# A change to a kernel

A Trainium2 kernel in Tile. Each change is traced through the code before it is run; then its result is given, and at the end why.

## The inputs

From the reference program:

~~~python
kernel_name = 'mk_macaron_d4_jaxref_r8_22bfd1'
~~~

The reference program's inputs, by name, type and shape:

~~~text
L0_attn_x: float32 [4, 1024, 128]
L0_attn_qkv_w: float32 [128, 384]
L0_attn_qkv_b: float32 [384]
L0_attn_out_w: float32 [128, 128]
L0_attn_out_b: float32 [128]
L0_attn_g_attn: float32 [128]
L0_attn_b_attn: float32 [128]
L0_attn_g1: float32 [128]
L0_attn_b1: float32 [128]
L0_attn_g2: float32 [128]
L0_attn_b2: float32 [128]
L0_attn_w_ctx: float32 [128, 128]
L0_attn_w_x: float32 [128, 128]
L0_attn_b_inl: float32 [128]
L0_attn_ff_w1: float32 [128, 512]
L0_attn_ff_b1: float32 [512]
L0_attn_ff_w2: float32 [512, 128]
L0_attn_ff_b2: float32 [128]
L0_ffn_w_gate: float32 [352, 128]
L0_ffn_w_up: float32 [352, 128]
L0_ffn_w_down: float32 [128, 352]
L1_attn_W_qkv: float32 [128, 384]
L1_attn_b_qkv: float32 [384]
L1_attn_W_out: float32 [128, 128]
L1_attn_b_out: float32 [128]
L1_ffn_gate_w: float32 [8, 128]
L1_ffn_gate_up_proj: float32 [8, 1024, 128]
L1_ffn_down_proj: float32 [8, 128, 512]
L2_attn_W_qkv: float32 [128, 384]
L2_attn_W_out: float32 [128, 128]
L2_ffn_shared_w1: float32 [512, 128]
L2_ffn_shared_w2: float32 [128, 512]
L2_ffn_experts_w1: float32 [8, 512, 128]
L2_ffn_experts_w2: float32 [8, 128, 512]
L2_ffn_gate_w: float32 [8, 128]
L3_attn_Wq: float32 [128, 128]
L3_attn_Wk: float32 [128, 128]
L3_attn_Wv: float32 [128, 128]
L3_attn_Wo: float32 [128, 128]
L3_ffn_w1_w: float32 [512, 128]
L3_ffn_w1_s: float32 [512]
L3_ffn_w2_w: float32 [512, 128]
L3_ffn_w2_s: float32 [512]
L3_ffn_h1_w: float32 [512, 512]
L3_ffn_h1_s: float32 [512]
L3_ffn_h2_w: float32 [512, 512]
L3_ffn_h2_s: float32 [512]
L3_ffn_w3_w: float32 [128, 512]
L3_ffn_w3_s: float32 [128]
~~~

## The kernel

This version passes the check below. Parts that the changes do not touch are left out, as marked.

~~~python
import math
from contextlib import ExitStack
import numpy as np
import concourse.bacc as bacc
import concourse.bass as bass
import concourse.tile as tile
from concourse import mybir
from concourse.bass_utils import run_bass_kernel_spmd
from concourse.masks import make_identity
F32 = mybir.dt.float32
I32 = mybir.dt.int32
BF16 = mybir.dt.bfloat16
# ... lines 13 to 17 left out
P = 128
B, S, D = 4, 1024, 128
H, HD = 16, 8
NG = 4
BLK = 512
TPB = BLK // P
NBLK = B * S // BLK
NT = S // P
# ... lines 26 to 28 left out
E = 8
FF = 512
NC = FF // P
TT = 512
NTT = (2 * B * S - E) // TT + E
CHUNK = 16
# ... lines 35 to 66 left out
        np.arange(0, HD, 2, dtype=np.float32) / np.float32(HD)
# ... lines 68 to 77 left out
def _layout(a):
# ... lines 79 to 110 left out
    o["gates"] = np.concatenate([a["L1_ffn_gate_w"].T, a["L2_ffn_gate_w"].T], 1)
    def experts(up, dn):
        rows = np.concatenate([up.transpose(0, 2, 1), down(dn).reshape(P, -1, FF).transpose(1, 0, 2)], 2)
        return rows.reshape(-1, rows.shape[-1])
    o["l1f_w"] = experts(a["L1_ffn_gate_up_proj"], a["L1_ffn_down_proj"])
    o["l2f_w"] = experts(a["L2_ffn_experts_w1"], a["L2_ffn_experts_w2"])
    o["l2s_w"] = experts(a["L2_ffn_shared_w1"][None], a["L2_ffn_shared_w2"][None])
    o["l2a_w"] = np.concatenate([a["L2_attn_W_qkv"], a["L2_attn_W_out"]], 1)
    o["rope"] = _rope_tables()
    o["l3a_w"] = np.concatenate([a[f"L3_attn_W{n}"].T for n in "qkvo"], 1)
    def wide(w):
        return w.reshape(w.shape[0], NC, P).transpose(2, 1, 0).reshape(P, -1)
# ... lines 123 to 132 left out
    o["l3f_s"] = np.concatenate(
        [_columns(a[f"L3_ffn_{n}_s"]) for n in ("w1", "w2", "h1", "h2", "w3")], 1
    )
    return {k: np.ascontiguousarray(v) for k, v in o.items()}
# ... lines 137 to 144 stand in the diff
    def __init__(self, ctx, tc, ins, out):
# ... lines 146 to 151 stand in the diff
        self.constants()
        self.load_x()
        self.load_weights()
        self.rows_in = tc.dram_tile([NTT * TT, D], F32, name="rows_in")
        self.rows_out = tc.dram_tile([NTT * TT, D], F32, name="rows_out")
        self.clear_rows()
    def big(self):
        return self.ps_big.tile([P, 2, BLK], F32, tag="big", name="big")
    def one(self, name="one"):
        return self.ps_one.tile([P, BLK], F32, tag="one", name=name)
    def acc(self):
        return self.one("acc")
    def tr(self):
        return self.one("tr")
    def constants(self):
        nc, c = self.nc, self.const
# ... lines 168 to 177 left out
        self.ones = c.tile([P, 1], F32, name="ones")
        nc.gpsimd.memset(self.ones, 1.0)
        self.below = c.tile([P, P], F32, name="below")
# ... lines 181 to 185 left out
        self.earlier = c.tile([P, P + E], F32, name="earlier")
        same, early = self.earlier[:, P:], self.earlier[:, :P].rearrange("p (t e) -> p t e", e=E)
# ... lines 188 to 199 left out
        self.tile_at, self.expert_at, self.lane = (
            c.tile([P, n], F32, name=name) for n, name in ((NTT, "tile_at"), (E, "expert_at"), (1, "lane"))
        )
        for t, step, up in ((self.tile_at, TT, 0), (self.expert_at, P, 0), (self.lane, 0, 1)):
            nc.gpsimd.iota(
                t, pattern=[[step, t.shape[-1]]], base=0, channel_multiplier=up,
# ... lines 206 to 221 left out
        self.order = c.tile([P, E], F32, name="order")
        nc.gpsimd.iota(
            self.order, pattern=[[-1, E]], base=E, channel_multiplier=0,
            allow_small_or_imprecise_dtypes=True,
        )
        self.neg_half = c.tile([P, TPB], F32, name="neg_half")
# ... lines 228 to 234 stand in the diff
        self.x = []
        for blk in range(NBLK):
            t = self.const.tile([P, TPB, D], F32, name=f"x{blk}", tag=f"x{blk}")
            self.nc.sync.dma_start(
                out=t,
                in_=self.ins["x"][blk * BLK : (blk + 1) * BLK, :].rearrange("(t p) d -> p t d", p=P),
            )
            self.x.append(t)
            if blk == 0:
                self.fp4_weights()
# ... lines 245 to 251 stand in the diff
        n = 16
        with self.tc.tile_pool(name="clear", bufs=1, side="right", reuse_waits="tile") as pool:
            zero = pool.tile([P, n * D], F32, name="zero")
            self.nc.gpsimd.memset(zero, 0.0)
            for at in range(0, NTT * TT, n * P):
                m = min(n, NTT * TT // P - at // P)
                self.nc.sync.dma_start(
                    out=self.rows_in[at : at + m * P, :].rearrange("(p k) d -> p (k d)", k=m), in_=zero[:, : m * D]
                )
    def bring(self, layer):
        side, names = WIDE[layer]
        stack = self.wide[layer] = ExitStack()
        pool = stack.enter_context(self.tc.tile_pool(name=layer, bufs=1, side=side, reuse_waits="tile"))
        for name in names:
            setattr(self, name, self.load(name, pool))
    def drop(self, layer):
        self.wide.pop(layer).close()
    def layernorm(self, dst, src):
        nc = self.nc
        st = self.small.tile([P, TPB, 6], F32, tag="ln_st", name="ln_st")
        mv = self.small.tile([P, TPB, 2], F32, tag="ln_mv", name="ln_mv")
        ve = self.small.tile([P, TPB], F32, tag="ln_ve", name="ln_ve")
        rs = self.small.tile([P, TPB], F32, tag="ln_rs", name="ln_rs")
        for i in range(TPB):
            nc.vector.bn_stats(st[:, i, :], src[:, i, :])
        for i in range(TPB):
            nc.vector.bn_aggr(mv[:, i, :], st[:, i, :])
        nc.vector.tensor_scalar(ve, mv[:, :, 1], LN_EPS, None, ALU.add)
        nc.gpsimd.tensor_tensor(rs, ve, self.neg_half, ALU.pow)
        for i in range(TPB):
            nc.vector.tensor_scalar(
                dst[:, i, :], src[:, i, :], mv[:, i, 0:1], rs[:, i : i + 1], ALU.subtract, ALU.mult
            )
    def transposed(self, tiles):
        ps = self.tr()
        for i, t in enumerate(tiles):
# ... lines 288 to 294 stand in the diff
        if dst is None:
            dst = pool.tile([P, BLK], F32, tag="xnT", name="xnT", bufs=2)
        self.nc.scalar.copy(dst, ps)
        return dst
    def residual(self, blk, yT, base=None):
        ps = self.transposed([yT[:, bass.ts(i, P)] for i in range(TPB)])
        x = self.x[blk]
        self.nc.vector.tensor_tensor(
            x, ps.rearrange("p (t d) -> p t d", d=D), x if base is None else base, ALU.add
        )
    def fp4(self, pool, src, p, n):
        nc, v = self.nc, self.nc.vector
        nb = n // FP4_BLOCK
        def t(tag, shape=(P, n)):
            return pool.tile(list(shape), F32, tag=f"fp4_{tag}{n}", name=f"fp4_{tag}")[:p]
        def blocks(a):
            return a.rearrange("p (b k) -> p b k", k=FP4_BLOCK)
        def spread(a):
            return a.unsqueeze(2).to_broadcast([p, nb, FP4_BLOCK])
        top, scale, half, inv = (t(x, (P, nb)) for x in ("top", "scale", "half", "inv"))
        y, a, w, q = (t(x) for x in "yawq")
        v.tensor_reduce(top, blocks(src), AX.X, ALU.max, apply_absolute_value=True)
        v.tensor_scalar(scale, top, 1.0 / 6.0, 1e-12, ALU.mult, ALU.max)
        v.reciprocal(inv, scale)
        v.tensor_scalar(half, scale, 0.5, None, ALU.mult)
        nc.gpsimd.tensor_tensor(blocks(y), blocks(src), spread(inv), ALU.mult)
# ... lines 321 to 334 left out
    def fp4_weights(self):
# ... lines 336 to 338 left out
        with self.tc.tile_pool(name="fp4w", bufs=1) as pool:
# ... lines 340 to 351 left out
    def l0_ffn(self, side):
        nc = self.nc
        with self.tc.tile_pool(name="l0f", bufs=2, side=side, reuse_waits="tile") as pool:
            for blk in range(NBLK):
                xn = pool.tile([P, TPB, D], F32, tag="xn", name="xn")
                self.layernorm(xn, self.x[blk])
                xq = self.fp4(pool, xn.rearrange("p t d -> p (t d)"), P, BLK)
                ps = self.transposed([xq[:, bass.ts(i, P)] for i in range(TPB)])
                xqT = pool.tile([P, BLK], F32, tag="xqT", name="xqT")
                nc.scalar.copy(xqT, ps)
                out = self.acc()
                for pair in range(TPB // 2):
                    h = pool.tile([P, 2, I0], F32, tag="h", name="h")
                    for i in range(2):
                        tok = bass.ts(2 * pair + i, P)
# ... lines 367 to 374 left out
                        nc.vector.tensor_tensor(h[:, i, :], sg, gu[:, 1, :I0], ALU.mult)
                    hq = self.fp4(pool, h.rearrange("p i f -> p (i f)"), P, 2 * I0)
                    for i in range(2):
                        ps = self.transposed([hq[:, i * I0 + c * C0 : i * I0 + (c + 1) * C0] for c in range(4)])
                        hqT = pool.tile([C0, 4, P], F32, tag="hqT", name="hqT")
                        nc.scalar.copy(hqT.rearrange("p c t -> p (c t)"), ps[:C0, :])
                        for c in range(4):
                            nc.tensor.matmul(
                                out[:, bass.ts(2 * pair + i, D)], lhsT=hqT[:, c, :], rhs=self.wdT[:, c, :],
                                start=c == 0, stop=c == 3,
# ... lines 385 to 390 stand in the diff
            self.nc.gpsimd.memset(t, 0.0)
        self.vas = [pool.tile([P, NT, VW], F32, tag=f"va{k}", name=f"va{k}", bufs=1) for k in range(2)]
        for t in self.vas:
            self.nc.gpsimd.memset(t, 1.0)
    def values(self, va, xnT, wv, bv):
        nc = self.nc
        for t4 in range(0, NT, TPB):
            ps = self.acc()
            for i in range(TPB):
                nc.tensor.matmul(
                    ps[:, bass.ts(i, D)], lhsT=xnT[:, bass.ts(t4 + i, P)], rhs=wv, start=True, stop=True
                )
            for i in range(TPB):
                nc.vector.tensor_tensor(
                    va[:, t4 + i, : H * (HD + 1)].rearrange("p (h d) -> p h d", d=HD + 1)[:, :, :HD],
                    ps[:, bass.ts(i, D)].rearrange("p (h d) -> p h d", d=HD),
                    bv.rearrange("p (h d) -> p h d", d=HD),
                    ALU.add,
                )
    def maxima(self, pool, out, mx, xnT, g, wqk, vecs, causal):
# ... lines 411 to 413 left out
        for half in range(S // BLK):
            cols = bass.ts(half, BLK)
# ... lines 416 to 423 left out
        for t in range(NT):
            n = (t + 1) * P if causal else S
            for c in range(0, n, BLK):
                w = min(n - c, BLK)
                diag = causal and c + w == n
                for pair in range(2):
                    heads = (2 * pair, 2 * pair + 1)
                    ps = self.big()
                    for j, i in enumerate(heads):
                        rows = slice(32 * i, 32 * i + 32)
# ... lines 434 to 447 left out
        first = TPB if causal else 0
        nc.vector.tensor_tensor(mx[:, first:, :, HD], part[:, first:, 0, :], part[:, first:, 1, :], ALU.min)
        qm = pool.tile([P, S], F32, tag="qm", name="qm", bufs=2)
        for half in range(S // BLK):
# ... lines 452 to 455 left out
    def weighted(self, pool, at, va, g, kT, qm, causal):
        nc = self.nc
        waiting = None
        for qb in range(S // BLK):
# ... lines 460 to 467 left out
            for kc in range(nk):
# ... lines 469 to 471 left out
                for pair in (1, 0):
                    for i in (2 * pair, 2 * pair + 1):
                        rows = slice(32 * i, 32 * i + 32)
# ... lines 475 to 505 left out
    def softmax_attention(self, pool, w, vecs, bv, causal, begin, end):
        wqk, wv = w[:, : 2 * H * 32], w[:, 2 * H * 32 : 2 * H * 32 + D]
        done, ats, steps, ends = {}, {}, 0, []
        def all_maxima():
            nonlocal steps
            for n in range(B * NG):
                b, g = divmod(n, NG)
                if g == 0:
                    xnT = begin(b)
                    self.values(self.vas[b % 2], xnT, wv, bv)
                    ats[b] = pool.tile([P, NT, D], F32, tag="at", name="at", bufs=2)
# ... lines 517 to 522 left out
        for n in range(B * NG):
# ... lines 524 to 527 left out
            kT, qm, _ = done.pop(n)
# ... lines 529 to 532 left out
            if g == NG - 1:
# ... lines 534 to 536 left out
                ends = [end(b, ats.pop(b))]
        for e in ends:
            for _ in e:
                pass
    def projected(self, pool, at, half, w, bias=None):
        nc = self.nc
        ps = self.transposed([at[:, half * TPB + i, :] for i in range(TPB)])
        aT = pool.tile([P, BLK], F32, tag="aT", name="aT", bufs=1)
        nc.scalar.copy(aT, ps)
        ps = self.acc()
        nc.tensor.matmul(ps, lhsT=w, rhs=aT, start=True, stop=True)
        yT = pool.tile([P, BLK], F32, tag="yT", name="yT", bufs=2)
        if bias is None:
            nc.scalar.copy(yT, ps)
# ... lines 551 to 553 left out
    def l1_attn(self, side):
        w, vecs = self.l1a_w, self.l1a_v
        with self.tc.tile_pool(name="l1a", bufs=2, side=side, reuse_waits="tile") as pool:
            self.attention_tiles(pool)
            def begin(b):
                xnT = pool.tile([P, S], F32, tag="xnT", name="xnT")
                for half in range(2):
                    self.normed(pool, 2 * b + half, xnT[:, bass.ts(half, BLK)])
                return xnT
            def end(b, at):
# ... lines 564 to 569 stand in the diff
        nc = self.nc
        w, vecs, w2 = self.l0a_w, self.l0a_v, self.l0a_w2
        at_col = iter(range(2 * NG, vecs.shape[1]))
        out_b, g_attn, b_attn, g1, b1, g2, b2, b_inl, ff_b2 = (
            vecs[:, c : c + 1] for c in (next(at_col) for _ in range(9))
        )
        ff_b1 = [vecs[:, c : c + 1] for c in at_col]
        w_ctx, w_x, ff_w1, ff_w2 = w2[:, :D], w2[:, D : 2 * D], w2[:, 2 * D : 2 * D + FF], w2[:, 2 * D + FF :]
        def affine(pool, z, g, b, dst=None, tag="lnT"):
            zn = pool.tile([P, TPB, D], F32, tag="zn", name="zn", bufs=2)
            self.layernorm(zn, z)
            ps = self.transposed([zn[:, i, :] for i in range(TPB)])
            if dst is None:
                dst = pool.tile([P, BLK], F32, tag=tag, name=tag, bufs=2)
            nc.vector.tensor_scalar(dst, ps, g, b, ALU.mult, ALU.add)
            return dst
        with self.tc.tile_pool(name="l0a", bufs=2, side=side, reuse_waits="tile") as pool:
            self.attention_tiles(pool)
            zs_of = {}
            def begin(b):
                xnT = pool.tile([P, S], F32, tag="xnT", name="xnT")
                zs_of[b] = []
                for half in range(2):
                    z = pool.tile([P, TPB, D], F32, tag="z", name="z", bufs=4)
                    self.layernorm(z, self.x[2 * b + half])
                    affine(pool, z, g_attn, b_attn, xnT[:, bass.ts(half, BLK)])
                    zs_of[b].append(z)
                return xnT
            def end(b, at):
                zs = zs_of.pop(b)
                ctxs, xss = [], []
                for half in range(2):
                    ctx = self.projected(pool, at, half, w[:, -D:], out_b)
# ... lines 603 to 609 left out
                for it in range(NUM_ITERS):
                    for half in range(2):
                        xs, vs = xss[half], vss[half]
# ... lines 613 to 622 left out
                        else:
                            nc.vector.tensor_tensor(u, u, vs, ALU.subtract)
                            nc.vector.scalar_tensor_tensor(vs, u, DT, vs, ALU.mult, ALU.add)
                        nc.vector.scalar_tensor_tensor(xs, vs, DT, xs, ALU.mult, ALU.add)
                        yield
                for half in range(2):
                    z = zs[half]
                    ps = self.transposed([xss[half][:, bass.ts(i, P)] for i in range(TPB)])
                    nc.vector.tensor_tensor(z, ps.rearrange("p (t d) -> p t d", d=D), z, ALU.add)
                    hT = affine(pool, z, g2, b2)
                    nc.gpsimd.tensor_tensor(z, z, self.x[2 * b + half], ALU.add)
                    gT = pool.tile([P, NC, BLK], F32, tag="gT", name="gT", bufs=1)
                    for pair in range(NC // 2):
                        ps = self.big()
                        for j in range(2):
                            nc.tensor.matmul(
                                ps[:, j, :], lhsT=ff_w1[:, bass.ts(2 * pair + j, P)], rhs=hT, start=True, stop=True
# ... lines 640 to 643 left out
                    ps = self.acc()
                    for c in range(NC):
                        nc.tensor.matmul(
                            ps, lhsT=ff_w2[:, bass.ts(c, D)], rhs=gT[:, c, :], start=c == 0, stop=c == NC - 1
                        )
                    yT = pool.tile([P, BLK], F32, tag="yT", name="yT", bufs=2)
                    nc.vector.tensor_scalar(yT, ps, ff_b2, None, ALU.add)
# ... lines 651 to 660 stand in the diff
        key = lg
        if not from_logits:
            top, total, key = t("top", (n,)), t("total", (n,)), t("probs", (n, E))
            v.tensor_reduce(top, lg, AX.X, ALU.max)
            v.tensor_tensor(key, lg, spread(top), ALU.subtract)
            nc.scalar.activation(key, key, AF.Exp)
            v.tensor_reduce(total, key, AX.X, ALU.add)
            v.reciprocal(total, total)
            v.tensor_tensor(key, key, spread(total), ALU.mult)
        def best(tag, key):
            m, mark, at = t(f"m{tag}", (n,)), t(f"mark{tag}", (n, E)), t(f"at{tag}", (n,))
            v.tensor_reduce(m, key, AX.X, ALU.max)
            v.tensor_tensor(mark, key, spread(m), ALU.is_equal)
            v.tensor_tensor(mark, mark, order, ALU.mult)
            v.tensor_reduce(at, mark, AX.X, ALU.max)
            v.tensor_tensor(mark, mark, spread(at), ALU.is_equal)
            return m, mark
        m1, mark1 = best(1, key)
# ... lines 679 to 685 stand in the diff
            v.tensor_scalar(w1, w2, 1.0, None, ALU.add)
            v.reciprocal(w1, w1)
            v.tensor_scalar(w1, w1, 0.5, None, ALU.mult)
            v.tensor_tensor(w2, w2, w1, ALU.mult)
        else:
            v.tensor_tensor(w2, m1, m2, ALU.add)
# ... lines 692 to 702 stand in the diff
            for key, m in (("left", E), ("end", E), ("total", 1), ("experts", NTT)):
                state[key] = t(key, (m,))
                nc.gpsimd.memset(state[key], 0.0)
        left, end, total, experts = (state[k] for k in ("left", "end", "total", "experts"))
# ... lines 707 to 721 stand in the diff
        v.tensor_tensor(new, count, left, ALU.subtract)
        v.tensor_scalar(new, new, 0.0, 1.0 / TT, ALU.max, ALU.mult)
        v.tensor_scalar(new, new, 0.5 - 0.5 / TT, WHOLE, ALU.add, ALU.add)
        v.tensor_scalar(new, new, WHOLE, float(TT), ALU.subtract, ALU.mult)
        before = t("before", (E, E))
        v.tensor_tensor(before, self.less, spread(new, E), ALU.mult)
        v.tensor_reduce(at, before, AX.X, ALU.add)
        v.tensor_scalar(at, at, total, None, ALU.add)
        v.tensor_tensor(to, at, new, ALU.add)
        jump, shift = (t(x, (E,)) for x in ("jump", "shift"))
        v.tensor_tensor(jump, at, end, ALU.subtract)
        v.tensor_tensor(shift, end, left, ALU.subtract)
        row = t("row", (n, E))
        v.tensor_tensor(row, rank, spread(left), ALU.is_ge)
# ... lines 736 to 742 stand in the diff
        v.tensor_copy(rows, found)
        own, upto = t("own", (NTT, E)), t("upto", (NTT, E))
        tiles = self.tile_at.unsqueeze(2).to_broadcast([P, NTT, E])
        v.tensor_tensor(own, tiles, spread(at, NTT), ALU.is_ge)
        v.tensor_tensor(upto, tiles, spread(to, NTT), ALU.is_lt)
        v.tensor_tensor(own, own, upto, ALU.mult)
        v.tensor_tensor(own, own, spread(self.expert_at, NTT), ALU.mult)
        owner = t("owner", (NTT,))
        v.tensor_reduce(owner, own, AX.X, ALU.add)
        state["experts"] = t("experts", (NTT,))
        v.tensor_tensor(state["experts"], experts, owner, ALU.add)
        opened = t("opened", (E,))
        v.tensor_scalar(opened, new, 0.0, None, ALU.is_gt)
        v.tensor_tensor(to, to, end, ALU.subtract)
        v.tensor_tensor(to, to, opened, ALU.mult)
        state["end"] = t("end", (E,))
        v.tensor_tensor(state["end"], end, to, ALU.add)
        v.tensor_tensor(count, new, count, ALU.subtract)
        state["left"] = t("left", (E,))
        v.tensor_tensor(state["left"], left, count, ALU.add)
        last = t("last", (1,))
# ... lines 764 to 814 stand in the diff
        def fetch(j):
            w = pool.tile([P, width], F32, tag="w", name="w", bufs=2)
# ... lines 817 to 823 stand in the diff
            )
            for put in puts:
                self.tc.add_manual_dep(got.ins, put.ins.name, SYNC, reason="its rows")
            ps = self.transposed([xr[:, i, :] for i in range(TPB)])
            xT = pool.tile([P, TT], F32, tag="xT", name="xT", bufs=2)
            nc.scalar.copy(xT, ps)
            return w, xT
        def leave(j, out):
# ... lines 832 to 838 stand in the diff
            )
        ready = fetch(0)
        waiting = None
        for j in range(NTT):
            w, xT = ready
            if j + 1 < NTT:
                ready = fetch(j + 1)
            out = product(w, xT)
            if waiting:
# ... lines 848 to 874 stand in the diff
                def down(c):
                    nc.tensor.matmul(
                        out, lhsT=w[:, 2 * FF + c * D : 2 * FF + (c + 1) * D], rhs=hs[c],
                        start=c == 0, stop=c == NC - 1,
                    )
                for c in range(NC):
                    gu = self.big()
                    for j in range(2):
# ... lines 883 to 889 stand in the diff
                    if c:
                        down(c - 1)
# ... lines 892 to 902 stand in the diff
                def down(pair, h):
                    for j in range(2):
                        c = 2 * pair + j
                        nc.tensor.matmul(
                            out, lhsT=w[:, FF + c * D : FF + (c + 1) * D], rhs=h[:, j, :],
                            start=c == 0, stop=c == NC - 1,
                        )
                for pair in range(NC // 2):
                    ps = self.big()
                    for j in range(2):
                        nc.tensor.matmul(
                            ps[:, j, :], lhsT=w[:, bass.ts(2 * pair + j, P)], rhs=xT, start=True, stop=True
                        )
                    h = pool.tile([P, 2, BLK], F32, tag="h", name="h", bufs=3)
                    nc.scalar.activation(h, ps, AF.Silu)
                    if waiting:
                        down(*waiting)
                    waiting = (pair, h)
# ... lines 921 to 929 stand in the diff
        with self.tc.tile_pool(name="la", bufs=2, side=side, reuse_waits="tile") as pool:
            for b in range(B):
                xnT = pool.tile([P, S], F32, tag="xnT", name="xnT")
                for half in range(2):
                    self.normed(pool, 2 * b + half, xnT[:, bass.ts(half, BLK)])
# ... lines 935 to 937 left out
                for t2 in range(0, NT, 2):
                    ps = self.big()
                    for j in range(2):
                        nc.tensor.matmul(
                            ps[:, j, : 3 * D], lhsT=xnT[:, bass.ts(t2 + j, P)], rhs=w[:, : 3 * D],
                            start=True, stop=True,
                        )
                    nc.scalar.copy(va[:, t2 : t2 + 2, :D], ps[:, :, QK : 3 * D])
                    qk = ps[:, :, :QK]
                    if rope is not None:
                        turned = pool.tile([P, 2, QK], F32, tag="turned", name="turned")
                        part = pool.tile([P, 2, QK], F32, tag="part", name="part")
                        for j in range(2):
                            src, a, s = (
                                z[:, j, :QK].rearrange("p (s h d) -> p s h d", s=2, d=HD) for z in (ps, turned, part)
                            )
                            cos, sin = (
                                rope[:, k, t2 + j].unsqueeze(2).to_broadcast([P, 2, H, HD]) for k in range(2)
                            )
                            v.tensor_tensor(a, src, cos, ALU.mult)
                            lo, hi = slice(0, HD // 2), slice(HD // 2, HD)
                            for to, of in ((lo, hi), (hi, lo)):
                                v.tensor_tensor(s[..., to], src[..., of], sin[..., to], ALU.mult)
                        v.tensor_tensor(turned, turned, part, ALU.add)
                        qk = turned
                    ex = pool.tile([P, 2, QK], F32, tag="ex", name="ex")
# ... lines 964 to 969 stand in the diff
                        ps[:, : D + 1], lhsT=feat[:, t, D:], rhs=va[:, t, :], start=t == 0, stop=t == NT - 1
                    )
                kv = pool.tile([P, D + H], F32, tag="kv", name="kv")
                ksum = self.small.tile([P, 1], F32, tag="ksum", name="ksum")
                v.tensor_copy(ksum, ps[:, D : D + 1])
                v.tensor_tensor(kv[:, :D], ps[:, :D], self.heads[:, :D], ALU.mult)
                v.tensor_scalar(kv[:, D:], self.heads[:, D:], ksum, None, ALU.mult)
                at = pool.tile([P, NT, D], F32, tag="at", name="at")
                for half in range(2):
                    ps = self.transposed([feat[:, half * TPB + i, :D] for i in range(TPB)])
                    qT = pool.tile([P, BLK], F32, tag="qT", name="qT")
                    nc.scalar.copy(qT, ps)
                    num = self.big().rearrange("p j (t c) -> p (j t) c", t=2)
                    for i in range(TPB):
                        nc.tensor.matmul(
                            num[:, i, : D + H], lhsT=qT[:, bass.ts(i, P)], rhs=kv, start=True, stop=True
                        )
                    den = self.small.tile([P, TPB, H], F32, tag="den", name="den")
                    v.tensor_scalar(
                        den, num[:, :, D : D + H], 1e-6, None, ALU.add if rope is None else ALU.max
                    )
                    v.reciprocal(den, den)
                    v.tensor_tensor(
                        at[:, bass.ts(half, TPB), :].rearrange("p t (h d) -> p t h d", d=HD),
                        num[:, :, :D].rearrange("p t (h d) -> p t h d", d=HD),
                        den.unsqueeze(3).to_broadcast([P, TPB, H, HD]),
# ... lines 996 to 1001 stand in the diff
        self.linear_attention(side, self.l3a_w, None)
    def l3_ffn(self, side):
        nc = self.nc
        w, s = self.l3f_w, self.l3f_s
        w1, w2 = w[:, :FF], w[:, FF : 2 * FF]
# ... lines 1007 to 1010 left out
        with self.tc.tile_pool(name="l3f", bufs=2, side=side, reuse_waits="tile") as pool:
            for two in range(0, NBLK, 2):
                hs = []
                for blk in (two, two + 1):
                    xnT = self.normed(pool, blk)
                    h = pool.tile([P, NC, BLK], F32, tag="h", name="h", bufs=4)
                    for c in range(NC):
                        ps = self.big()
                        for j, m in enumerate((w1, w2)):
                            nc.tensor.matmul(ps[:, j, :], lhsT=m[:, bass.ts(c, P)], rhs=xnT, start=True, stop=True)
                        nc.scalar.activation(h[:, c, :], ps[:, 0, :], AF.Silu, scale=scale(0, c))
                        nc.vector.scalar_tensor_tensor(
# ... lines 1023 to 1028 stand in the diff
                        for pair in range(NC // 2):
                            ps = self.big()
                            for j in range(2):
                                for i in range(NC):
# ... lines 1033 to 1041 left out
                for z, blk in enumerate((two, two + 1)):
                    ps = self.acc()
                    for c in range(NC):
                        nc.tensor.matmul(
                            ps, lhsT=w3[:, bass.ts(c, D)], rhs=hs[z][:, c, :], start=c == 0, stop=c == NC - 1
                        )
                    yT = pool.tile([P, BLK], F32, tag="yT", name="yT", bufs=2)
                    nc.vector.tensor_scalar(yT, ps, scale(4, 0), 0.5, ALU.mult, ALU.mult)
                    self.residual(blk, yT)
    def store(self, blk):
        self.nc.sync.dma_start(
# ... lines 1053 to 1065 stand in the diff
    nc = bacc.Bacc("TRN2", target_bir_lowering=False, num_devices=1)
    ins = {
        k: nc.dram_tensor(f"in_{k}", v.shape, mybir.dt.from_np(v.dtype), kind="ExternalInput").ap()
        for k, v in arrays.items()
    }
    out = nc.dram_tensor("out", (B * S, D), F32, kind="ExternalOutput").ap()
    with tile.TileContext(nc) as tc, ExitStack() as ctx:
        _Kernel(ctx, tc, ins, out).run(steps)
    return nc
def kernel(**inputs):
# ... lines 1076 to 1078 left out
    return r.results[0]["out"].reshape(B, S, D)
~~~

## The check

Each version is built for the chip and then run in the instruction-level simulator with its race detector on. The run must end, and the outputs must be finite and agree with the reference within bounds. A version can fail by a data race, a semaphore race, a deadlock, NaN or inf, wrong values, a read of memory that it has not written, or a refusal by the build. The simulator fills memory that was never written with NaN and refuses most reads of bytes that still belong to an earlier tile. Tile gives a tile its slot at its first write; tiles of one tag take their slots in the order in which the code first writes them, while other ready work may be reordered; a deadlock over slots is found when the kernel is built.

## Change 1, to the kernel above

~~~diff
--- before.py
+++ after.py
@@ -137,8 +137,8 @@
 WIDE = {"l3f": ("right", ("l3f_w",))}
 STEPS = (
     ("l0_ffn", "left"), ("l0_attn", "right"), ("l0_ffn", "left"),
-    ("l1_ffn", "right"), ("l1_attn", "left"), ("l1_ffn", "right"),
-    ("l2_ffn", "left"), "+l3f", ("l2_attn", "right"), ("l2_ffn", "left"),
+    ("l1_ffn", "right", (4, 3, 1)), ("l1_attn", "left"), ("l1_ffn", "right", (4, 2, 2)),
+    ("l2_ffn", "left", (2, 2, 2, 2)), ("l2_attn", "right"), "+l3f", ("l2_ffn", "left", (4, 2, 2)),
     ("l3_ffn", "right"), ("l3_attn", "left"), ("l3_ffn", "right"), "-l3f",
 )
 class _Kernel:
@@ -146,6 +146,8 @@
         self.tc, self.nc, self.ins, self.out = tc, tc.nc, ins, out
         self.const = ctx.enter_context(tc.tile_pool(name="const", bufs=1))
         self.small = ctx.enter_context(tc.tile_pool(name="small", bufs=4))
+        self.mix = ctx.enter_context(tc.tile_pool(name="mix", bufs=2))
+        self.makers, self.follow = {}, None
         self.ps_big = ctx.enter_context(tc.tile_pool(name="ps_big", bufs=2, space=PSUM))
         self.ps_one = ctx.enter_context(tc.tile_pool(name="ps_one", bufs=4, space=PSUM))
         self.wide = {}
@@ -228,7 +230,7 @@
         nc.gpsimd.memset(self.neg_half, -0.5)
     def load(self, name, pool=None):
         src = self.ins[name]
-        t = (pool or self.const).tile(list(src.shape), src.dtype, name=name, tag=name)
+        t = (pool or self.const).tile(list(src.shape), src.dtype, name=name, tag=name, bufs=1)
         self.nc.sync.dma_start(out=t, in_=src)
         return t
     def load_x(self):
@@ -245,7 +247,7 @@
     def load_weights(self):
         for name in (
             "l0a_w", "l0a_bv", "l0a_v", "l0a_w2", "gates", "l1a_w", "l1a_bv", "l1a_v",
-            "l2a_w", "rope", "l3a_w", "l3f_s", "l2s_w",
+            "l2a_w", "rope", "l3a_w", "l3f_s",
         ):
             setattr(self, name, self.load(name))
     def clear_rows(self):
@@ -288,7 +290,15 @@
             n = t.shape[-1]
             self.nc.tensor.transpose(ps[:n, i * P : (i + 1) * P], t, self.ident)
         return ps
+    def need(self, *blocks):
+        for blk in blocks:
+            if blk in self.makers:
+                self.makers.pop(blk)()
+    def done(self, blk):
+        if self.follow:
+            self.follow(blk)
     def normed(self, pool, blk, dst=None):
+        self.need(blk)
         xn = pool.tile([P, TPB, D], F32, tag="xn", name="xn", bufs=2)
         self.layernorm(xn, self.x[blk])
         ps = self.transposed([xn[:, i, :] for i in range(TPB)])
@@ -385,6 +395,7 @@
                             )
                 x = self.x[blk].rearrange("p t d -> p (t d)")
                 nc.vector.scalar_tensor_tensor(x, out, 0.5, x, ALU.mult, ALU.add)
+                self.done(blk)
     def attention_tiles(self, pool):
         self.mxs = [pool.tile([P, NT, 4, 32], F32, tag=f"mx{k}", name=f"mx{k}", bufs=1) for k in range(2)]
         for t in self.mxs:
@@ -564,6 +575,7 @@
                 for half in range(2):
                     yT = self.projected(pool, at, half, w[:, -D:], vecs[:, 2 * NG : 2 * NG + 1])
                     self.residual(2 * b + half, yT)
+                    self.done(2 * b + half)
                     yield
             self.softmax_attention(pool, w, vecs, self.l1a_bv, False, begin, end)
     def l0_attn(self, side):
@@ -651,10 +663,12 @@
                     self.residual(2 * b + half, yT, z)
                     yield
             self.softmax_attention(pool, w, vecs, self.l0a_bv, True, begin, end)
-    def router(self, pool, lg, n, from_logits):
+    def router(self, pool, lg, n, from_logits, w1, w2):
         nc, v = self.nc, self.nc.vector
         def t(tag, shape):
-            return pool.tile([P, *shape], F32, tag=f"r_{tag}", name=f"r_{tag}")
+            size = CHUNK * (E if len(shape) > 1 else 1)
+            a = pool.tile([P, size], F32, tag=f"r_{tag}", name=f"r_{tag}", bufs=1)[:, : math.prod(shape)]
+            return a.rearrange("p (n e) -> p n e", e=E) if len(shape) > 1 else a
         def spread(a):
             return a.unsqueeze(2).to_broadcast([P, n, E])
         order = self.order.unsqueeze(1).to_broadcast([P, n, E])
@@ -679,7 +693,6 @@
         rest = t("rest", (n, E))
         v.scalar_tensor_tensor(rest, mark1, -1e30, key, ALU.mult, ALU.add)
         m2, mark2 = best(2, rest)
-        w1, w2 = t("w1", (n,)), t("w2", (n,))
         if from_logits:
             v.tensor_tensor(w2, m2, m1, ALU.subtract)
             nc.scalar.activation(w2, w2, AF.Exp)
@@ -692,11 +705,14 @@
             v.reciprocal(w2, w2)
             v.scalar_tensor_tensor(w1, m1, 0.5, w2, ALU.mult, ALU.mult)
             v.scalar_tensor_tensor(w2, m2, 0.5, w2, ALU.mult, ALU.mult)
-        return mark1, mark2, w1, w2
-    def placed(self, pool, marks, state, n):
+        return mark1, mark2
+    def placed(self, pool, marks, state, n, rows):
         nc, v = self.nc, self.nc.vector
+        kept = ("left", "end", "total", "experts")
         def t(tag, shape, dtype=F32):
-            return pool.tile([P, *shape], dtype, tag=f"p_{tag}", name=f"p_{tag}")
+            name = f"p_{tag}{n}" if n in shape[:1] or (2, n) == shape else f"p_{tag}"
+            name = name if tag not in kept else f"p_{tag}"
+            return pool.tile([P, *shape], dtype, tag=name, name=name, bufs=2 if tag in kept else 1)
         def spread(a, k=n):
             return a.unsqueeze(1).to_broadcast([P, k, E])
         if not state:
@@ -707,15 +723,16 @@
         mark = t("mark", (n, E))
         v.tensor_tensor(mark, *marks, ALU.add)
         flat = mark.rearrange("p t e -> p (t e)")
+        m = n * E
         ps = self.acc()
-        nc.tensor.matmul(ps[:, :1], lhsT=flat, rhs=self.ones, start=True, stop=True)
-        sums = t("sums", (P,))
-        v.tensor_copy(sums, ps[:, :1].to_broadcast([P, P]))
+        nc.tensor.matmul(ps[:m, :1], lhsT=flat, rhs=self.ones, start=True, stop=True)
+        sums = t("sums", (P,))[:m]
+        v.tensor_copy(sums, ps[:m, :1].to_broadcast([m, P]))
         ps = self.acc()
-        nc.tensor.matmul(ps[:, P : P + E], lhsT=sums, rhs=self.earlier[:, P:], start=True, stop=True)
-        nc.tensor.matmul(ps[:, :P], lhsT=self.below, rhs=flat, start=True, stop=False)
-        nc.tensor.matmul(ps[:, :P], lhsT=sums, rhs=self.earlier[:, :P], start=False, stop=True)
-        rank = ps[:, :P].rearrange("p (t e) -> p t e", e=E)
+        nc.tensor.matmul(ps[:, P : P + E], lhsT=sums, rhs=self.earlier[:m, P:], start=True, stop=True)
+        nc.tensor.matmul(ps[:, :m], lhsT=self.below, rhs=flat, start=True, stop=False)
+        nc.tensor.matmul(ps[:, :m], lhsT=sums, rhs=self.earlier[:m, :m], start=False, stop=True)
+        rank = ps[:, :m].rearrange("p (t e) -> p t e", e=E)
         count = t("count", (E,))
         v.tensor_copy(count, ps[:, P : P + E])
         new, at, to = (t(x, (E,)) for x in ("new", "at", "to"))
@@ -736,7 +753,7 @@
         v.tensor_tensor(row, row, spread(jump), ALU.mult)
         v.tensor_tensor(row, row, spread(shift), ALU.add)
         v.tensor_tensor(row, row, rank, ALU.add)
-        found, rows = t("found", (2, n)), t("rows", (2, n), I32)
+        found = t("found", (2, n))
         for k in range(2):
             v.tensor_tensor(marks[k], marks[k], row, ALU.mult)
             v.tensor_reduce(found[:, k, :], marks[k], AX.X, ALU.add)
@@ -764,51 +781,57 @@
         v.tensor_reduce(last, new, AX.X, ALU.add)
         state["total"] = t("total", (1,))
         v.tensor_tensor(state["total"], total, last, ALU.add)
-        return rows
-    def routed(self, pool, gate, from_logits, keep):
+    def routing(self, pool, gate, from_logits, keep, together):
         nc, v = self.nc, self.nc.vector
-        blocks = CHUNK // TPB
-        state, chunks, xs, puts = {}, [], [], []
-        for first in range(0, NBLK, blocks):
-            lg = pool.tile([P, CHUNK, E], F32, tag="lg", name="lg", bufs=2)
-            xns = []
-            for k in range(blocks):
-                blk = first + k
-                xn = pool.tile([P, TPB, D], F32, tag="xn", name="xn", bufs=NBLK)
-                self.layernorm(xn, self.x[blk])
-                xns.append(xn)
-                ps = self.transposed([xn[:, i, :] for i in range(TPB)])
-                xnT = pool.tile([P, BLK], F32, tag="xnT", name="xnT", bufs=NBLK if keep else 2)
-                nc.scalar.copy(xnT, ps)
-                xs.append(xnT)
-                ps = self.acc()
-                for i in range(TPB):
-                    nc.tensor.matmul(
-                        ps[:, i * E : (i + 1) * E], lhsT=xnT[:, bass.ts(i, P)], rhs=gate, start=True, stop=True
-                    )
-                v.tensor_copy(
-                    lg[:, k * TPB : (k + 1) * TPB, :].rearrange("p t e -> p (t e)"), ps[:, : TPB * E]
+        rows = self.mix.tile([P, 2, NBLK * TPB], I32, tag="rows", name="rows")
+        weights = self.mix.tile([P, 2, NBLK * TPB], F32, tag="weights", name="weights")
+        state, xs, puts, gathered = {}, [], [], []
+        ends = [sum(together[: i + 1]) for i in range(len(together))]
+        def front(blk):
+            xn = pool.tile([P, TPB, D], F32, tag="xn", name="xn", bufs=max(together) + 1)
+            self.layernorm(xn, self.x[blk])
+            ps = self.transposed([xn[:, i, :] for i in range(TPB)])
+            xnT = pool.tile([P, BLK], F32, tag="xnT", name="xnT", bufs=NBLK if keep else 2)
+            nc.scalar.copy(xnT, ps)
+            xs.append(xnT)
+            ps = self.acc()
+            for i in range(TPB):
+                nc.tensor.matmul(
+                    ps[:, i * E : (i + 1) * E], lhsT=xnT[:, bass.ts(i, P)], rhs=gate, start=True, stop=True
                 )
-            mark1, mark2, *weights = self.router(pool, lg, CHUNK, from_logits)
-            rows = self.placed(pool, (mark1, mark2), state, CHUNK)
-            for t in range(CHUNK):
+            if not gathered:
+                gathered.append(pool.tile([P, CHUNK, E], F32, tag="lg", name="lg", bufs=2))
+            lg = gathered[0]
+            k = len(gathered) - 1
+            v.tensor_copy(lg[:, k * TPB : (k + 1) * TPB, :].rearrange("p t e -> p (t e)"), ps[:, : TPB * E])
+            gathered.append(xn)
+            if blk + 1 not in ends:
+                return
+            n = (k + 1) * TPB
+            these = slice((blk + 1) * TPB - n, (blk + 1) * TPB)
+            marks = self.router(pool, lg[:, :n, :], n, from_logits, weights[:, 0, these], weights[:, 1, these])
+            self.placed(pool, marks, state, n, rows[:, :, these])
+            for t in range(n):
                 for k in range(2):
+                    at = these.start + t
                     put = nc.gpsimd.indirect_dma_start(
-                        out=self.rows_in[:, :], out_offset=bass.IndirectOffsetOnAxis(ap=rows[:, k, t : t + 1], axis=0),
-                        in_=xns[t // TPB][:, t % TPB, :], in_offset=None,
+                        out=self.rows_in[:, :], out_offset=bass.IndirectOffsetOnAxis(ap=rows[:, k, at : at + 1], axis=0),
+                        in_=gathered[1 + t // TPB][:, t % TPB, :], in_offset=None,
                     )
                     puts.append(put)
-            chunks.append((rows, weights))
-        which = pool.tile([P, NTT], I32, tag="which", name="which")
-        v.tensor_scalar(which, state["experts"], self.lane, None, ALU.add)
-        return chunks, which, xs, self.apart(puts)
+            gathered.clear()
+        def last():
+            which = pool.tile([P, NTT], I32, tag="which", name="which")
+            v.tensor_scalar(which, state["experts"], self.lane, None, ALU.add)
+            self.apart(puts)
+            return which
+        return front, last, rows, weights, xs, puts
     def apart(self, puts):
         self.groups = getattr(self, "groups", 0) + 1
         for put in puts:
             self.tc.add_to_no_dep_group(f"puts{self.groups}", put.ins)
         for put in puts:
             self.tc.declare_no_dep(put.ins, group=f"puts{self.groups}", reason="distinct rows")
-        return puts
     def expert_tiles(self, pool, weights, which, puts, product):
         nc = self.nc
         width = weights.shape[-1]
@@ -817,7 +840,7 @@
             nc.gpsimd.indirect_dma_start(
                 out=w, out_offset=None, in_=weights, in_offset=bass.IndirectOffsetOnAxis(ap=which[:, j : j + 1], axis=0)
             )
-            xr = pool.tile([P, TPB, D], F32, tag="xr", name="xr", bufs=2)
+            xr = pool.tile([P, TPB, D], F32, tag="rt", name="xr", bufs=3)
             got = nc.sync.dma_start(
                 out=xr.rearrange("p t d -> p (t d)"),
                 in_=self.rows_in[j * TT : (j + 1) * TT, :].rearrange("(p t) d -> p (t d)", t=TPB),
@@ -832,7 +855,7 @@
             yT = pool.tile([P, TT], F32, tag="yT", name="yT", bufs=2)
             nc.vector.tensor_copy(yT, out)
             ps = self.transposed([yT[:, bass.ts(i, P)] for i in range(TPB)])
-            yr = pool.tile([P, TT], F32, tag="yr", name="yr", bufs=2)
+            yr = pool.tile([P, TT], F32, tag="rt", name="yr", bufs=3)
             nc.vector.tensor_copy(yr, ps)
             nc.sync.dma_start(
                 out=self.rows_out[j * TT : (j + 1) * TT, :].rearrange("(p t) d -> p (t d)", t=TPB), in_=yr
@@ -848,27 +871,31 @@
                 leave(*waiting)
             waiting = (j, out)
         leave(*waiting)
-    def combined(self, pool, chunks):
-        nc = self.nc
-        for t in range(NBLK * TPB):
-            rows, weights = chunks[t // CHUNK]
-            c = t % CHUNK
-            x = self.x[t // TPB][:, t % TPB, :]
-            for k in range(2):
-                y = pool.tile([P, D], F32, tag="y", name="y", bufs=8)
-                nc.gpsimd.indirect_dma_start(
-                    out=y, out_offset=None, in_=self.rows_out[:, :],
-                    in_offset=bass.IndirectOffsetOnAxis(ap=rows[:, k, c : c + 1], axis=0),
-                )
-                nc.vector.scalar_tensor_tensor(x, y, weights[k][:, c : c + 1], x, ALU.mult, ALU.add)
+    def combined(self, rows, weights):
+        nc = self.nc
+        def maker(blk):
+            for t in range(blk * TPB, (blk + 1) * TPB):
+                x = self.x[blk][:, t % TPB, :]
+                for k in range(2):
+                    y = self.mix.tile([P, D], F32, tag="y", name="y", bufs=8)
+                    nc.gpsimd.indirect_dma_start(
+                        out=y, out_offset=None, in_=self.rows_out[:, :],
+                        in_offset=bass.IndirectOffsetOnAxis(ap=rows[:, k, t : t + 1], axis=0),
+                    )
+                    nc.vector.scalar_tensor_tensor(x, y, weights[:, k, t : t + 1], x, ALU.mult, ALU.add)
+        for blk in range(NBLK):
+            self.makers[blk] = lambda blk=blk: maker(blk)
     def half_residual(self, pool, blk, out):
         yT = pool.tile([P, BLK], F32, tag="yT", name="yT", bufs=2)
         self.nc.scalar.mul(yT, out, 0.5)
         self.residual(blk, yT)
-    def l1_ffn(self, side):
-        nc = self.nc
-        with self.tc.tile_pool(name="l1f", bufs=2, side=side, reuse_waits="tile") as pool:
-            chunks, which, _, puts = self.routed(pool, self.gates[:, :E], False, False)
+    def l1_ffn(self, side, together):
+        nc = self.nc
+        stack = ExitStack()
+        pool = stack.enter_context(self.tc.tile_pool(name="l1f", bufs=2, side=side, reuse_waits="tile"))
+        front, last, rows, weights, _, puts = self.routing(pool, self.gates[:, :E], False, False, together)
+        def body():
+            which = last()
             def product(w, xT):
                 out = self.acc()
                 hs = []
@@ -883,7 +910,7 @@
                         nc.tensor.matmul(
                             gu[:, j, :], lhsT=w[:, bass.ts(j * NC + c, P)], rhs=xT, start=True, stop=True
                         )
-                    h = pool.tile([P, TT], F32, tag="h", name="h", bufs=4)
+                    h = pool.tile([P, TT], F32, tag="h", name="h", bufs=3)
                     nc.scalar.activation(h, gu[:, 0, :], AF.Silu)
                     nc.vector.tensor_tensor(h, h, gu[:, 1, :], ALU.mult)
                     hs.append(h)
@@ -892,11 +919,17 @@
                 down(NC - 1)
                 return out
             self.expert_tiles(pool, self.ins["l1f_w"], which, puts, product)
-            self.combined(pool, chunks)
-    def l2_ffn(self, side):
-        nc = self.nc
-        with self.tc.tile_pool(name="l2f", bufs=2, side=side, reuse_waits="tile") as pool:
-            chunks, which, xs, puts = self.routed(pool, self.gates[:, E:], True, True)
+            stack.close()
+            self.combined(rows, weights)
+        return front, body
+    def l2_ffn(self, side, together):
+        nc = self.nc
+        stack = ExitStack()
+        pool = stack.enter_context(self.tc.tile_pool(name="l2f", bufs=2, side=side, reuse_waits="tile"))
+        shared = self.load("l2s_w", pool)
+        front, last, rows, weights, xs, puts = self.routing(pool, self.gates[:, E:], True, True, together)
+        def body():
+            which = last()
             def product(w, xT):
                 out = self.acc()
                 waiting = None
@@ -921,9 +954,11 @@
                 down(*waiting)
                 return out
             for blk in range(NBLK):
-                self.half_residual(pool, blk, product(self.l2s_w, xs[blk]))
+                self.half_residual(pool, blk, product(shared, xs[blk]))
             self.expert_tiles(pool, self.ins["l2f_w"], which, puts, product)
-            self.combined(pool, chunks)
+            stack.close()
+            self.combined(rows, weights)
+        return front, body
     def linear_attention(self, side, w, rope):
         nc, v = self.nc, self.nc.vector
         QK = 2 * D
@@ -964,6 +999,8 @@
                     v.tensor_scalar(ex, qk, 0.0, None, ALU.min)
                     nc.scalar.activation(ex, ex, AF.Exp)
                     v.scalar_tensor_tensor(feat[:, t2 : t2 + 2, :], qk, 0.0, ex, ALU.max, ALU.add)
+                if b + 1 < B:
+                    self.need(2 * b + 2, 2 * b + 3)
                 ps = self.acc()
                 for t in range(NT):
                     nc.tensor.matmul(
@@ -996,6 +1033,7 @@
                         ALU.mult,
                     )
                     self.residual(2 * b + half, self.projected(pool, at, half, w[:, 3 * D :]))
+                    self.done(2 * b + half)
     def l2_attn(self, side):
         self.linear_attention(side, self.l2a_w, self.rope)
     def l3_attn(self, side):
@@ -1023,6 +1061,7 @@
                             h[:, c, :], ps[:, 1, :], scale(1, c), h[:, c, :], ALU.mult, ALU.mult
                         )
                     hs.append(h)
+                self.need(two + 2, two + 3)
                 for k, m in ((2, h1), (3, h2)):
                     for z in range(2):
                         h = pool.tile([P, NC, BLK], F32, tag="h", name="h", bufs=4)
@@ -1053,13 +1092,29 @@
             out=self.out[blk * BLK : (blk + 1) * BLK, :].rearrange("(t p) d -> p t d", p=P), in_=self.x[blk]
         )
     def run(self, steps):
-        for step in steps:
+        body = None
+        for i, step in enumerate(steps):
             if step[0] == "+":
                 self.bring(step[1:])
-            elif step[0] == "-":
+                continue
+            if step[0] == "-":
                 self.drop(step[1:])
+                continue
+            behind = [z for z in steps[i + 1 :] if not isinstance(z, str)][:1]
+            then = None
+            if behind and len(behind[0]) > 2:
+                name, *how = behind[0]
+                self.follow, then = getattr(self, name)(*how)
+            if body:
+                body()
             else:
-                getattr(self, step[0])(step[1])
+                getattr(self, step[0])(*step[1:])
+            if body and then:
+                for blk in range(NBLK):
+                    self.need(blk)
+                    self.done(blk)
+            body, self.follow = then, None
+        self.need(*range(NBLK))
         for blk in range(NBLK):
             self.store(blk)
 def program(arrays, steps=STEPS):
~~~

### Trace

1. Hunks in order.
- STEPS: `l1_ffn` and `l2_ffn` gain a tuple; `+l3f` moves behind `l2_attn`.
- `__init__`: pool `mix` (bufs 2), `makers`, `follow`.
- `load`: `bufs=1`; `l2s_w` leaves the constants.
- `need`/`done`, called from `normed`, `l0_ffn`, both attentions and `l3_ffn`.
- `router`: fixed-size tiles with one slot; w1 and w2 come from outside.
- `placed`: tags by n, `m = n * E`, matmuls cut to m.
- `routing`: `front(blk)` and `last()`; groups by `together`; xn has max+1 slots.
- `expert_tiles`: xr and yr share tag `rt`, 3 slots. l1 `h` goes from 4 to 3.
- `combined`: deferred makers using `mix`.
- `l1_ffn`/`l2_ffn`: return (front, body); `run` drives them.

2. `run`. At step 2 (`l0_ffn` left) `behind[0]` is `("l1_ffn","right",(4,3,1))`, so l1f opens on the right and `follow` is its front. Step 3 runs the body; its successor `l1_attn` has length 2, so `then` is None. At `l1_attn` (left) the second l1f opens right. At the second `l1_ffn`, l2f opens left, the body closes right, and the loop does `need(blk)`, `done(blk)` for 0..7. The first l2 body runs next. At `l2_attn` (right) the string is filtered out and l2f opens left; `+l3f` then opens on an empty right side. The l2 body closes left, and `l3_ffn` stacks above l3f. Each side stays last-in first-out.

3. Does `done` come in block order and after the last write of x? `l0_ffn` calls it after `scalar_tensor_tensor(x, out, 0.5, x, ...)`; `l1_attn` after `residual(2 * b + half, yT)`; linear attention after its residual. The generator driving in `softmax_attention` is partly left out, but `ends` holds one generator at a time and the tail drains it; whether an earlier one is drained lies in unseen lines. On the printed lines the order is 0..7.

4. Groups for (4,3,1): `ends` = [4,7,8]. Block 0: `gathered` = [lg], k=0, columns 0:4, then xn appended. Block 3: k=3, n=16, these = 0:16; puts take `gathered[1 + t // TPB]`, indices 1..4. Clear. Blocks 4 to 6: n=12, these 16:28. Block 7: n=4, these 28:32. All 32 columns of `rows` and `weights` are written once. The reused loop name k is harmless, as n was formed earlier.

5. xn slots: 5. Blocks 0..3 hold four, block 4 takes the fifth, block 5 waits for xn0, whose last readers are puts already issued at block 3. In the (2,2,2,2) case with 3 slots, xn3 waits for xn0, released by the first group's puts. No wait points forward.

6. `router` shapes: size is 16 or 128 elements, cut to `math.prod(shape)`, then split with e=8. For n=4 that is 32 elements as [P,4,8]. Only `lg[:, :n, :]` is read, all written. `w2` is written first in both branches (`tensor_tensor(w2, m2, m1, ...)` or `(w2, m1, m2, ...)`), and w1 before its reads. One-slot tags are reused only after `placed` of the earlier group has read its marks, all earlier in the code.

7. `placed` tags. Suspicion: n=8 equals E, so `p_new8` and `p_before8` appear. Does one tag get two meanings? Names still include the tag, and `kept` forces `p_left`, `p_end`, `p_total`, `p_experts` regardless. With two slots, left0 (memset) and left1 live together; left2 takes left0's slot, last read in group 1. `last()` reads the newest experts. That closes it.

8. Matmuls at n=4, m=32: `ps[:32,:1]` from lhsT flat [128,32]; sums is [32,128], fully written by the broadcast copy. Then contraction over 32 rows with `self.earlier[:m, P:]` gives [128,8], and `earlier[:m, :m]` gives [128,32]. Index t*8+e is a prefix for smaller n, so truncation is exact. The counts group finishes before the `start=True` of the rank group clears written-bits in that bank; the Trainium skill's PSUM page says only the bits are cleared, not data, so the counts survive. The following `start=False` adds over the same columns. Legal for m of 32, 64, 96 and 128.

9. Row arithmetic with smaller chunks: count=10, left=100 gives new=0 (rounding 0.499 down), row = rank + end - left, left becomes 90. With count=130, left=100, new=512; ranks from 100 go to at+rank-100. The 23-tile bound still holds, since an expert opens a tile only when its old one is full.

10. `mix` lifetimes. `rows` has 2 slots. The third layer's tile is first written at l2 front block 1; tile 1's readers ran in `l1_attn`'s `begin`. The fourth is written during `l2_attn`; tile 2's readers ran in the need/done loop. Makers read `rows` after `stack.close()`, but `mix` lives to the end. y has 8 slots, each written by its gather and read once.

11. Are makers always run before x is read or `rows_out` rewritten? `l1_attn` goes through `normed`, which calls `need`. The l1-to-l2 loop calls `need` first. `l2_attn` and `l3_ffn` use `normed`; the early `need(two + 2, two + 3)` at two=6 names absent blocks 8, 9 and skips them. `l0_ffn` and `l0_attn` bypass `need`, but no makers exist then. x in between: the l2 shared residuals come before `combined`, front reads before both.

12. DRAM order on `rows_in`. The next layer's puts now run inside attention. Their data come from x, which comes from gathers over the whole `rows_out`, which follow all stores, which follow all reads of `rows_in`. The Trainium skill's DMA page says queues do not order two DMAs; here the chain is semaphore-ordered data dependence. `apart(puts)` waives only put against put, whose rows are distinct, and `last()` runs it before the reads; each read gets `add_manual_dep` on every put, the list being complete by then.

13. `rt`: write order xr0, xr1, xr2, yr0, xr3, yr1. Each xr is transposed inside its own `fetch`, so yr0 takes xr0's freed slot and xr3 takes xr1's. yr frees after its store. No cycle. l1 `h` with 3: h3 needs h0, read by `down(0)` issued at c=1. Closed.

14. PSUM `one`, 4 slots: front takes a transpose tile, an acc, then two more accs in turn, each last read before the next. It is called after the caller's own result has been consumed. `product` still holds out, the waiting out and a transpose tile.

15. Space: l1f now coexists with `l1_attn` and l2f with l1f. l1f is about 50 KiB, l2f about 70; `mix` adds about 5 and the constants lose 4. Pool contents in the attentions are partly left out, so the total cannot be formed.

16. Weighing. No fault was found. The riskiest new access is the put into `rows_in` during attention, closed by the gather chain of step 12 and `add_manual_dep(got.ins, put.ins.name, SYNC, ...)`. The residual risk is space in unseen pools. The forecast is a pass.

Verdict before the run: it passes the check (chance of passing: 82 in 100).

### Result

The version passed the check. It also gave the right result on a Trainium2 chip.

## Why change 1 passed

A near version deadlocked:

~~~text
DeadlockException: Deadlock detected!
Tile xnT_28760 (needed by I-28761, InstTensorCopy from kernel.py::796) is waiting for a slot of tag 'xnT' (without tag= or offset=, a tile's tag is its name) of pool 'l2f' (bufs=8); all of that tag's slots are held by xnT_27558, xnT_27656, xnT_27824, xnT_27896, xnT_28166, xnT_28232, xnT_28426, xnT_28498.
If the tiles on a line above must be live at the same time, raise bufs= for their tag or give some of them another tag.
  line 1131, in kernel: nc = program(arrays)
  line 1126, in program: with tile.TileContext(nc) as tc, ExitStack() as ctx:
~~~

From that version to this one:

~~~diff
--- before.py
+++ after.py
@@ -295,5 +295,4 @@
             if blk in self.makers:
                 self.makers.pop(blk)()
-                self.done(blk)
     def done(self, blk):
         if self.follow:
@@ -1111,6 +1110,8 @@
             else:
                 getattr(self, step[0])(*step[1:])
-            if then:
-                self.need(*range(NBLK))
+            if body and then:
+                for blk in range(NBLK):
+                    self.need(blk)
+                    self.done(blk)
             body, self.follow = then, None
         self.need(*range(NBLK))
~~~

The riskiest point is how often `front(blk)` runs per layer. With `keep` true, l2f's `xnT` has `bufs=NBLK`, which is 8, and every tile stays live until the body reads `product(shared, xs[blk])`. Eight fronts fit and a ninth cannot. That rule comes from the code; the message shows it enforced.

In the near version `need` itself called `self.done(blk)`. During `l2_attn` the first l2 layer's makers are pending while `follow` is already the next l2 layer's front. `normed` calls `need(blk)` for blocks 0 and 1, and `self.need(2 * b + 2, 2 * b + 3)` does so for the later ones, so a front would run there, before the attention residual, and `self.done(2 * b + half)` would run another for the same block. By the printed calls the fronts go 0, 1, 2, 3, 0, 1, 4, 5, 2; the ninth asks for a slot. The message names pool `l2f`, `bufs=8`, eight holders and one waiting `xnT`. That this is the second l2f is likely, since the message does not say which.

Here `need` only runs the maker, so each block's front comes from `done` after its residual. Only body-to-body succession, l1 into l2, lacks such calls, and `if body and then:` supplies `need(blk)` and `done(blk)` there once per block. Without `body and`, the loop would front again after an attention (not run).

The trace in hindsight. The forecast was right. Steps 2 and 3 decided it: the loop over 0..7 after the second l1 body, and `done` after each residual. They checked order rather than count. The trace never weighed the eight `xnT` slots of l2f under `keep` against the number of fronts, nor said why `need` must not call `done`. Step 3 rested on left-out generator driving, and step 15's pool sizes were estimates. The pass settles that the pools fit and that the build finds no slot cycle; the chip result was right too. The trace named no fault.

To carry over. When a change hangs the next layer's per-block front on completion hooks, count for every pair of consecutive steps how often each block fires it, and compare that with the slots of tiles kept until the later body; confirm it fires after the block's last write.
